# A change to a kernel

A Trainium2 kernel in Tile. Each change is traced through the code before it is run; then its result is given, and at the end why.

## The kernel

This version passes the check below. Lines that stand in the diff are not repeated here, as marked.

~~~python
# ... lines 1 to 4 stand in the diff
import concourse.tile as tile
from concourse import mybir
from concourse._compat import with_exitstack
F32 = mybir.dt.float32
F16 = mybir.dt.float16
BF16 = mybir.dt.bfloat16
AF = mybir.ActivationFunctionType
ALU = mybir.AluOpType
AX = mybir.AxisListType
PSUM = bass.MemoryType.PSUM
DRAM = bass.MemoryType.DRAM
EPS = 1e-5
H = 16
DH = 64
N = 1024
D = 512
NQB = N // 128
NPAIR = H // 2
SX = 256.0
SZ = 8.0
SW = 256.0
SK = 16.0
# ... lines 27 to 39 stand in the diff
def shape_constants():
    tok = np.arange(N)
    kaug = np.zeros((64, N), np.float32)
    kaugn = np.zeros((64, 2), np.float32)
    qaug = np.zeros((H, 17, N), np.float32)
    s = _slopes() * np.float32(256.0)
    hi = s.astype(np.float16).astype(np.float32)
    lo = s - hi
    for r in range(NQB):
        for half in range(2):
            row = 47 + 2 * r + half
            kaug[row] = (tok - 128 * r) / 16.0
            kaugn[row] = (np.array([-2, -1]) - 128 * r) / 16.0
            qaug[:, row - 47] = np.where(tok[None, :] // 128 == r, (lo if half else hi)[:, None], 0.0)
    kaug[63] = SK
    kaugn[63] = SK
    kaugn = np.tile(kaugn[:, None, :], (1, H, 1)).reshape(64, 2 * H)
    pick = np.zeros((128, NQB), np.float32)
    for row in range(128):
        if (row % 64) < 48:
            pick[row, (row % 16) // 2] = 1.0
    return {
        "kaug": kaug.astype(np.float16),
        "kaugn": kaugn.astype(np.float16),
# ... lines 64 to 81 stand in the diff
    def rows(ap, width, name):
        t = const.tile([128, width], F32, name=name)
        nc.sync.dma_start(t, ap.unsqueeze(0).to_broadcast([128, width]))
        return t
    gz = rows(norm_g, D, "gz")
    bz = rows(norm_b, D, "bz")
    gl = rows(ln_g, D, "gl")
    bl = rows(ln_b, D, "bl")
    nc.vector.tensor_scalar_mul(gz, gz, SZ)
    nc.vector.tensor_scalar_mul(bz, bz, SZ)
    qks = rows(q_scale, DH, "qks")
    kss = rows(k_scale, DH, "kss")
    nc.vector.tensor_mul(qks, qks, kss)
    nc.vector.tensor_scalar_mul(qks, qks, 8.0)
    ident = const.tile([128, 128], BF16, name="ident")
    nc.gpsimd.memset(ident, 0.0)
    nc.gpsimd.affine_select(out=ident, in_=ident, pattern=[[-1, 128]], compare_op=ALU.not_equal,
                            fill=1.0, base=0, channel_multiplier=1)
    upper = const.tile([128, 128], BF16, name="upper")
    nc.gpsimd.memset(upper, BIG)
    nc.gpsimd.affine_select(out=upper, in_=upper, pattern=[[1, 128]], compare_op=ALU.is_gt,
                            fill=0.0, base=0, channel_multiplier=-1)
# ... lines 104 to 170 stand in the diff
    qscr = [dr.tile([N, H * 128], F16, name=f"qscr{b}") for b in range(B)]
    kscr = [dr.tile([N, H * 128], F16, name=f"kscr{b}") for b in range(B)]
# ... lines 173 to 312 stand in the diff
            end = 128 * (qb + 1)
            for c0 in range(0, end, 512):
# ... lines 315 to 503 stand in the diff
    "null_kv": "L0_attn_null_kv", "Wout": "L0_attn_Wout", "ln_g": "L0_ffn_ln_g", "ln_b": "L0_ffn_ln_b",
}
def kernel(**inputs):
    import concourse.bacc as _bacc
    from concourse.bass_utils import run_bass_kernel_spmd as _run
    nc = _bacc.Bacc("TRN2", target_bir_lowering=False, num_devices=1)
    arrays, args = {}, {}
    given = {k: np.ascontiguousarray(inputs[v]) for k, v in _INS.items()}
    given.update(shape_constants())
    for name, a in given.items():
        arrays[f"in_{name}_dram"] = a
        args[name] = nc.dram_tensor(f"in_{name}_dram", a.shape, mybir.dt.from_np(a.dtype), kind="ExternalInput").ap()
    out = nc.dram_tensor("out_0_dram", given["x"].shape, F32, kind="ExternalOutput").ap()
    with tile.TileContext(nc) as tc:
        attention_block(tc, out=out, **args)
    r = _run(nc, [arrays], core_ids=[0])
    return r.results[0]["out_0_dram"]
~~~

## The check

Each version is built for the chip and then run in the instruction-level simulator with its race detector on. The run must end, and the outputs must be finite and agree with the reference within bounds. A version can fail by a data race, a semaphore race, a deadlock, NaN or inf, wrong values, a read of memory that it has not written, or a refusal by the build. The simulator fills memory that was never written with NaN and refuses most reads of bytes that still belong to an earlier tile. Tile gives a tile its slot at its first write; tiles of one tag take their slots in the order in which the code first writes them, while other ready work may be reordered; a deadlock over slots is found when the kernel is built.

## Change 1, to the kernel above

~~~diff
--- before.py
+++ after.py
@@ -1,4 +1,4 @@
-import itertools
+import collections
 import math
 import numpy as np
 import concourse.bass as bass
@@ -27,13 +27,22 @@
 SV = 16.0
 LOGSP = 9.0 * math.log(2.0)
 BIG = -1.0e30
+NBUF = 4
+PB = 4
+PFB = 3
+OFB = 2
+KQB = 4
+QNB = 3
 SKEW = 2
-POOL_LO = {(0, 2), (1, 2), (1, 5)}
-NBUF = 4
-NLN = 10
-GUARD_END = 1.0
 GLEAD = 2
+PLEAD = 5
+FLAG = 2
+GAP = 2
+FBURST = 0.2
+SLOT = 0.8
+POOL_LO = {(0, 1), (1, 1), (1, 4)}
 AUG0 = 111
+PIN = ["tensor", "scalar", "vector", "gpsimd"]
 def _slopes():
     start = 2.0 ** (-2.0 ** (-(math.log2(H) - 3)))
     return np.array([start * start**i for i in range(H)], dtype=np.float32)
@@ -64,18 +73,71 @@
         "qaug": qaug.astype(np.float16),
         "pick": pick.astype(np.float16),
     }
+class _Queue:
+    def __init__(self, tc, eng):
+        self.tc, self.eng, self.last = tc, eng, None
+    def __getattr__(self, name):
+        f = getattr(self.eng, name)
+        if not callable(f):
+            return f
+        def call(*a, **k):
+            r = f(*a, **k)
+            ins = getattr(r, "ins", None)
+            if ins is not None:
+                if self.last is not None:
+                    self.tc.add_manual_dep(
+                        ins, self.last,
+                        mybir.DependencyInfo(mybir.DependencyClass.NoSync, mybir.DependencyReason.DATA),
+                        reason="program order")
+                self.last = ins.name
+            return r
+        return call
+class InOrder:
+    def __init__(self, tc, names):
+        self._nc = tc.nc
+        for n in names:
+            setattr(self, n, _Queue(tc, getattr(tc.nc, n)))
+    def __getattr__(self, name):
+        return getattr(self._nc, name)
 @with_exitstack
 def attention_block(ctx, tc, x, norm_g, norm_b, Wq, Wkv, q_scale, k_scale, null_kv, Wout, ln_g, ln_b,
                     kaug, kaugn, qaug, pick, out):
-    nc = tc.nc
+    nc = InOrder(tc, PIN)
     B = x.shape[0]
     const = ctx.enter_context(tc.tile_pool(name="const", bufs=1))
     pa = ctx.enter_context(tc.tile_pool(name="pa", bufs=2))
     pn = ctx.enter_context(tc.tile_pool(name="pn", bufs=2))
-    pp = ctx.enter_context(tc.tile_pool(name="pp", bufs=3))
+    pp = ctx.enter_context(tc.tile_pool(name="pp", bufs=PB))
     sm = ctx.enter_context(tc.tile_pool(name="sm", bufs=4))
     dr = ctx.enter_context(tc.tile_pool(name="dr", bufs=1, space=DRAM))
     ps_p = ctx.enter_context(tc.tile_pool(name="ps_p", bufs=2, space=PSUM))
+    ps_g = ctx.enter_context(tc.tile_pool(name="ps_g", bufs=2, space=PSUM))
+    ps_s = ctx.enter_context(tc.tile_pool(name="ps_s", bufs=2, space=PSUM))
+    ps_o = ctx.enter_context(tc.tile_pool(name="ps_o", bufs=2, space=PSUM))
+    flows = []
+    gap = [1]
+    sent = collections.Counter()
+    class Flow:
+        def __init__(self, gen):
+            self.gen, self.wait, self.done = gen, 1, False
+            flows.append(self)
+        def step(self):
+            w = next(self.gen, None)
+            if w is None:
+                self.done = True
+                flows.remove(self)
+            else:
+                self.wait = w
+        def finish(self):
+            while not self.done:
+                self.step()
+    def tick():
+        for f in list(flows):
+            f.wait -= 1
+            if f.wait <= 0 and not f.done:
+                f.step()
+    def cost(n):
+        return max(27.0, n / 2.4) + 3.0
     def fl(ap):
         return ap.rearrange("p a b -> p (a b)")
     nc.scalar.preload_act_table_set("natural_log_exp_and_others")
@@ -104,67 +166,85 @@
     gmask = const.tile([128, N], BF16, name="gmask")
     nc.gpsimd.memset(gmask[:, : N - 128], 0.0)
     nc.gpsimd.tensor_copy(gmask[:, N - 128 :], upper)
-    def rsqrt(v, width, gain, tag):
+    def rsqrt(v, width, gain, tag, box):
         y = sm.tile([128, width], F32, name=tag + "y", tag=tag + "y")
         nc.scalar.activation(y, v, AF.Ln)
         nc.scalar.activation(y, y, AF.Exp, scale=-0.5)
+        yield gap[0]
         t = sm.tile([128, width], F32, name=tag + "t", tag=tag + "t")
         nc.gpsimd.tensor_tensor(t, y, y, ALU.mult)
         nc.gpsimd.tensor_tensor(t, t, v, ALU.mult)
         nc.gpsimd.tensor_scalar(t, t, -0.5 * gain, 1.5 * gain, ALU.mult, ALU.add)
         nc.gpsimd.tensor_tensor(y, y, t, ALU.mult)
-        return y
+        box.append(y)
+        yield gap[0]
     def weight(rows_, cols, name):
         return tuple(const.tile([128, rows_ // 128, cols], F16, name=name + x) for x in "hl")
-    def split_weight(w, pool, src, cols, o, chunks):
+    def split_weight(w, pool, src, cols, o, chunks, ahead):
         for c in chunks:
-            st = pool.tile([128, 512], F32, name="wst", tag="wst", bufs=6)
+            st = pool.tile([128, 512], F32, name="wst", tag="wst", bufs=7)
             nc.sync.dma_start(st, src[c * 128 : (c + 1) * 128, cols])
-            hi, lo = w[0][:, c, o : o + 512], w[1][:, c, o : o + 512]
-            nc.scalar.activation(hi, st, AF.Copy, scale=SW)
-            nc.vector.scalar_tensor_tensor(lo, st, SW, hi, ALU.mult, ALU.subtract)
+            ahead.append((w, c, o, st))
+    def split_chunk(w, c, o, st, eng):
+        hi, lo = w[0][:, c, o : o + 512], w[1][:, c, o : o + 512]
+        nc.scalar.activation(hi, st, AF.Copy, scale=SW)
+        eng.scalar_tensor_tensor(lo, st, SW, hi, ALU.mult, ALU.subtract)
     wk, wv, wq = weight(D, 1024, "wk"), weight(D, 1024, "wv"), weight(D, 1024, "wq")
     wo = weight(1024, D, "wo")
     def nulls():
         nkv = null_kv.rearrange("h (n s) d -> s (h n) d", s=2)
-        nk = pa.tile([32, DH], F32, name="nk", tag="xt")
+        nk = wp.tile([32, DH], F32, name="nk", tag="nk", bufs=2)
         nc.sync.dma_start(nk, nkv[0])
-        nsq = pa.tile([32, DH], F32, name="nsq", tag="nsq", bufs=1)
+        nsq = wp.tile([32, DH], F32, name="nsq", tag="nsq", bufs=1)
+        yield 4
         nc.vector.tensor_mul(nsq, nk, nk)
         nss = sm.tile([128, 1], F32, name="nss", tag="nss")
         nc.vector.memset(nss, 1.0)
         nc.vector.tensor_reduce(nss[:32], nsq, AX.X, ALU.add)
         nc.vector.tensor_scalar_max(nss, nss, 1e-24)
-        nrn = rsqrt(nss, 1, SK, "n")
+        box = []
+        yield from rsqrt(nss, 1, SK, "n", box)
+        nrn = box[0]
         nc.vector.tensor_scalar(nk, nk, nrn[:32, 0:1], None, ALU.mult)
-        nkf = pa.tile([32, 2, DH], F16, name="nkf", tag="nkf", bufs=1)
+        nkf = wp.tile([32, 2, DH], F16, name="nkf", tag="nkf", bufs=1)
         nc.vector.tensor_copy(nkf[:, 0], nk)
         nc.vector.tensor_tensor(nkf[:, 1], nk, nkf[:, 0], ALU.subtract)
+        yield 1
         nc.sync.dma_start_transpose(kan.unsqueeze(1), fl(nkf))
+        yield 4
         nc.sync.dma_start(kbn[0:64], kan[0:64])
         nc.sync.dma_start(kbn[64:128], kaugn)
-        nv = pa.tile([32, DH], F32, name="nv", tag="xt")
+        nv = wp.tile([32, DH], F32, name="nv", tag="nk", bufs=2)
         nc.sync.dma_start(nv, nkv[1])
-        nvf = pa.tile([32, 2, 65], F16, name="nvf", tag="nvf", bufs=1)
+        nvf = wp.tile([32, 2, 65], F16, name="nvf", tag="nvf", bufs=1)
+        yield 4
         nc.scalar.activation(nvf[:, 0, 0:64], nv, AF.Copy, scale=SV)
         nc.vector.scalar_tensor_tensor(nvf[:, 1, 0:64], nv, SV, nvf[:, 0, 0:64], ALU.mult, ALU.subtract)
         nc.vector.memset(nvf[:, 0, 64:65], 1.0)
         nc.vector.memset(nvf[:, 1, 64:65], 0.0)
+        yield 2
         nvd = dr.tile([32, 2, 65], F16, name="nvd")
         nc.sync.dma_start(nvd, nvf)
-        nvr = pa.tile([128, NPAIR, 65], F16, name="nvr", tag="nvr", bufs=1)
-        nc.vector.memset(nvr, 0.0)
-        nvs = nvd.rearrange("(p e n) s d -> e n s p d", e=2, n=2)
+        yield 4
+        nvs = nvd.rearrange("(p e n) s d -> e s n p d", e=2, n=2)
+        nvz = dr.tile([2, 4, NQB, 2, NPAIR, 65], F16, name="nvz")
+        zero = wp.tile([16, NPAIR * 65], F16, name="zero", tag="zero", bufs=1)
+        nc.vector.memset(zero, 0.0)
         for e in range(2):
             for part, s in ((0, 0), (1, 0), (2, 1)):
-                for qb in range(NQB):
-                    r0 = 64 * e + 16 * part + 2 * qb
-                    nc.sync.dma_start(nvr[r0 : r0 + 2], nvs[e, :, s])
+                for i in range(2):
+                    nc.sync.dma_start(nvz[e, part, :, i], nvs[e, s, i].unsqueeze(0).to_broadcast([NQB, NPAIR, 65]))
+            nc.sync.dma_start(nvz[e, 3].rearrange("q n p d -> (q n) (p d)"), zero)
+        yield 6
+        nvr = wp.tile([128, NPAIR, 65], F16, name="nvr", tag="nvr", bufs=1)
+        nc.sync.dma_start(nvr, nvz.rearrange("e s q n p d -> (e s q n) p d"))
         pickt = const.tile([128, NQB], F16, name="pickt")
         nc.sync.dma_start(pickt, pick)
+        yield 6
         for pr in range(NPAIR):
             nc.gpsimd.tensor_tensor(vsel[:, pr], nvr[:, pr].unsqueeze(1).to_broadcast([128, NQB, 65]),
                                     pickt.unsqueeze(2).to_broadcast([128, NQB, 65]), ALU.mult)
+            yield 2
     kan = const.tile([128, 2 * H], F16, name="kan")
     kbn = const.tile([128, 2 * H], F16, name="kbn")
     vsel = const.tile([128, NPAIR, NQB, 65], F16, name="vsel")
@@ -173,140 +253,174 @@
     vscr = [dr.tile([N, H * 129], F16, name=f"vscr{b}") for b in range(B)]
     oscr = [dr.tile([N, NPAIR * 256], F16, name=f"oscr{b}") for b in range(B)]
     base = [dr.tile([N, D], F32, name=f"base{b}") for b in range(B)]
+    nts = {}
     def norm_stats(v, tag):
         st = sm.tile([128, nc.vector.BN_STATS_DIM], F32, name=tag + "st", tag=tag + "st")
         nc.vector.bn_stats(st, v)
         mv = sm.tile([128, nc.vector.BN_AGGR_DIM], F32, name=tag + "mv", tag=tag + "mv")
         nc.vector.bn_aggr(mv, st)
         ve = sm.tile([128, 1], F32, name=tag + "ve", tag=tag + "ve")
-        nc.gpsimd.tensor_scalar(ve, mv[:, 1:2], EPS, None, ALU.add)
-        return mv, rsqrt(ve, 1, 1.0, tag)
-    def normalize(T, pl):
+        nc.vector.tensor_scalar_add(ve, mv[:, 1:2], EPS)
+        return mv, ve
+    def normalize(T, pl, lag):
         b, tt = divmod(T, NQB)
         rs = slice(tt * 128, (tt + 1) * 128)
         xt = pl.tile([128, D], F32, name="xt", tag="xt")
         nc.sync.dma_start(xt, x[b, rs])
-        yield
-        mv1, r1 = norm_stats(xt, "l1")
-        yield
+        yield 4
+        mv1, ve = norm_stats(xt, "l1")
+        yield 1
+        r1 = []
+        yield from rsqrt(ve, 1, 1.0, "l1", r1)
         xn = pl.tile([128, D], F32, name="xn", tag="xn", bufs=1)
-        nc.vector.tensor_scalar(xn, xt, mv1[:, 0:1], r1[:, 0:1], ALU.subtract, ALU.mult)
-        yield
-        mv2, r2 = norm_stats(xn, "l2")
+        nc.vector.tensor_scalar(xn, xt, mv1[:, 0:1], r1[0][:, 0:1], ALU.subtract, ALU.mult)
+        mv2, ve = norm_stats(xn, "l2")
+        yield 1
         nat = pl.tile([128, 4, D], F16, name="nat", tag="nat", bufs=1)
         nc.scalar.activation(nat[:, 0], xn, AF.Copy, scale=SX)
-        yield
+        r2 = []
+        yield from rsqrt(ve, 1, 1.0, "l2", r2)
+        z = pl.tile([128, D], F32, name="z", tag="z")
+        nc.vector.tensor_scalar(z, xn, mv2[:, 0:1], r2[0][:, 0:1], ALU.subtract, ALU.mult)
         nc.vector.scalar_tensor_tensor(nat[:, 1], xn, SX, nat[:, 0], ALU.mult, ALU.subtract)
-        z = pl.tile([128, D], F32, name="z", tag="z")
-        nc.vector.tensor_scalar(z, xn, mv2[:, 0:1], r2[:, 0:1], ALU.subtract, ALU.mult)
+        yield lag
         zg = pl.tile([128, D], F32, name="zg", tag="zg", bufs=1)
         nc.gpsimd.tensor_tensor(zg, z, gz, ALU.mult)
-        yield
+        yield lag
         nc.gpsimd.tensor_tensor(zg, zg, bz, ALU.add)
+        yield lag
         nc.scalar.copy(nat[:, 2], zg)
-        yield
+        yield 1
         nc.vector.tensor_tensor(nat[:, 3], zg, nat[:, 2], ALU.subtract)
+        yield 1
         nt = pl.tile([128, 16, 128], F16, name="nt", tag="nt")
         nc.sync.dma_start_transpose(nt, fl(nat))
         nts[T] = nt
-        yield
+        yield 1
         nc.gpsimd.tensor_tensor(z, z, gl, ALU.mult)
-        yield
+        yield lag
         nc.gpsimd.tensor_tensor(z, z, bl, ALU.add)
-        yield
+        yield lag
         nc.gpsimd.tensor_tensor(z, z, xt, ALU.add)
+        yield 2
         nc.sync.dma_start(base[b][rs], z)
-        yield
-    def project(T, nt, pools=None):
+    def normed(p, floor, gain, tag, box):
+        qn = pn.tile([128, 8, DH], F32, name="qn", tag="qn", bufs=QNB)
+        nc.scalar.copy(fl(qn), p)
+        sq = pn.tile([128, 8, DH], F32, name="sq", tag="sq", bufs=1)
+        nc.scalar.activation(sq, qn, AF.Square)
+        yield gap[0]
+        ss = sm.tile([128, 8], F32, name=tag + "ss", tag=tag + "ss")
+        nc.vector.tensor_reduce(ss, sq, AX.X, ALU.add)
+        nc.vector.tensor_scalar_max(ss, ss, floor)
+        yield gap[0]
+        rn = []
+        yield from rsqrt(ss, 8, gain, tag, rn)
+        nc.vector.tensor_tensor(qn, qn, rn[0].unsqueeze(2).to_broadcast([128, 8, DH]), ALU.mult)
+        box.append(qn)
+        yield gap[0]
+    def evac_k(p, b, rs, half):
+        box = []
+        yield from normed(p, (1e-12 * SX * SW) ** 2, SK, "k", box)
+        ko = pn.tile([128, 8, 128], F16, name="ko", tag="kqv", bufs=KQB)
+        nc.scalar.copy(ko[:, :, 0:64], box[0])
+        yield gap[0]
+        nc.gpsimd.tensor_tensor(ko[:, :, 64:128], box[0], ko[:, :, 0:64], ALU.subtract)
+        yield gap[0] + 1
+        sent["kq", b] += 1
+        nc.sync.dma_start(kscr[b][rs, half * 1024 : half * 1024 + 1024], fl(ko))
+    def evac_q(p, b, rs, half):
+        box = []
+        yield from normed(p, (1e-12 * SZ * SW) ** 2, 1.0, "q", box)
+        qn = box[0]
+        nc.gpsimd.tensor_tensor(qn, qn, qks.unsqueeze(1).to_broadcast([128, 8, DH]), ALU.mult)
+        yield gap[0] + 1
+        qo = pn.tile([128, 8, 128], F16, name="qo", tag="kqv", bufs=KQB)
+        nc.scalar.copy(qo[:, :, 64:128], qn)
+        yield gap[0]
+        nc.gpsimd.tensor_tensor(qo[:, :, 0:64], qn, qo[:, :, 64:128], ALU.subtract)
+        yield gap[0] + 1
+        sent["kq", b] += 1
+        nc.sync.dma_start(qscr[b][rs, half * 1024 : half * 1024 + 1024], fl(qo))
+    def evac_v(p, b, rs, half):
+        vo = pn.tile([128, 8, 129], F16, name="vo", tag="kqv", bufs=KQB)
+        pv = p.rearrange("p (h d) -> p h d", d=DH)
+        nc.scalar.activation(vo[:, :, 64:128], pv, AF.Copy, scale=SV / (SX * SW))
+        nc.gpsimd.memset(vo[:, :, 128:129], 1.0)
+        yield gap[0]
+        nc.vector.scalar_tensor_tensor(vo[:, :, 0:64], pv, SV / (SX * SW), vo[:, :, 64:128], ALU.mult, ALU.subtract)
+        yield gap[0]
+        sent["v", b] += 1
+        nc.sync.dma_start(vscr[b][rs, half * 8 * 129 : (half + 1) * 8 * 129], fl(vo))
+    def project(T):
         b, tt = divmod(T, NQB)
         rs = slice(tt * 128, (tt + 1) * 128)
-        def product(w, first, half):
-            pool = next(pools) if pools else ps_p
-            p = pool.tile([128, 512], F32, name="pj", tag="pj")
+        nt = nts.pop(T)
+        for half in range(2):
             cols = slice(half * 512, half * 512 + 512)
-            for c in range(4):
-                hi, lo = nt[:, first + c], nt[:, first + 4 + c]
-                if c == 2:
-                    yield
-                nc.tensor.matmul(p, hi, w[0][:, c, cols], start=(c == 0), stop=False)
-                nc.tensor.matmul(p, hi, w[1][:, c, cols], start=False, stop=False)
-                nc.tensor.matmul(p, lo, w[0][:, c, cols], start=False, stop=(c == 3))
-            yield p
-        def normed(p, floor, gain, tag):
-            qn = pn.tile([128, 8, DH], F32, name="qn", tag="qn")
-            nc.scalar.copy(fl(qn), p)
-            sq = pn.tile([128, 8, DH], F32, name="sq", tag="sq", bufs=1)
-            nc.scalar.activation(sq, qn, AF.Square)
-            ss = sm.tile([128, 8], F32, name=tag + "ss", tag=tag + "ss")
-            nc.vector.tensor_reduce(ss, sq, AX.X, ALU.add)
-            nc.gpsimd.tensor_scalar(ss, ss, floor, None, ALU.max)
-            rn = rsqrt(ss, 8, gain, tag)
-            nc.vector.tensor_tensor(qn, qn, rn.unsqueeze(2).to_broadcast([128, 8, DH]), ALU.mult)
-            return qn
-        for half in range(2):
-            hc = slice(half * 1024, half * 1024 + 1024)
-            for p in product(wk, 0, half):
-                yield
-            kn = normed(p, (1e-12 * SX * SW) ** 2, SK, "k")
-            ko = pn.tile([128, 8, 128], F16, name="ko", tag="kqv", bufs=4)
-            nc.scalar.copy(ko[:, :, 0:64], kn)
-            nc.vector.tensor_tensor(ko[:, :, 64:128], kn, ko[:, :, 0:64], ALU.subtract)
-            nc.sync.dma_start(kscr[b][rs, hc], fl(ko))
-            yield
-            for p in product(wv, 0, half):
-                yield
-            vo = pn.tile([128, 8, 129], F16, name="vo", tag="kqv", bufs=4)
-            pv = p.rearrange("p (h d) -> p h d", d=DH)
-            nc.scalar.activation(vo[:, :, 64:128], pv, AF.Copy, scale=SV / (SX * SW))
-            nc.vector.scalar_tensor_tensor(vo[:, :, 0:64], pv, SV / (SX * SW), vo[:, :, 64:128],
-                                           ALU.mult, ALU.subtract)
-            nc.gpsimd.memset(vo[:, :, 128:129], 1.0)
-            nc.sync.dma_start(vscr[b][rs, half * 8 * 129 : (half + 1) * 8 * 129], fl(vo))
-            yield
-            for p in product(wq, 8, half):
-                yield
-            qn = normed(p, (1e-12 * SZ * SW) ** 2, 1.0, "q")
-            nc.gpsimd.tensor_tensor(qn, qn, qks.unsqueeze(1).to_broadcast([128, 8, DH]), ALU.mult)
-            qo = pn.tile([128, 8, 128], F16, name="qo", tag="kqv", bufs=4)
-            nc.scalar.copy(qo[:, :, 64:128], qn)
-            nc.vector.tensor_tensor(qo[:, :, 0:64], qn, qo[:, :, 64:128], ALU.subtract)
-            nc.sync.dma_start(qscr[b][rs, hc], fl(qo))
-            yield
-    vts = {}
+            for w, first, evac in ((wk, 0, evac_k), (wv, 0, evac_v), (wq, 8, evac_q)):
+                weights_ready(w, half)
+                p = ps_p.tile([128, 512], F32, name="pj", tag="pj")
+                for c in range(4):
+                    hi, lo = nt[:, first + c], nt[:, first + 4 + c]
+                    nc.tensor.matmul(p, hi, w[0][:, c, cols], start=(c == 0), stop=False)
+                    yield cost(512)
+                    nc.tensor.matmul(p, hi, w[1][:, c, cols], start=False, stop=False)
+                    yield cost(512)
+                    nc.tensor.matmul(p, lo, w[0][:, c, cols], start=False, stop=(c == 3))
+                    if c == 3:
+                        Flow(evac(p, b, rs, half))
+                    yield cost(512)
+    vts, ofs, states, tTs = {}, {}, {}, {}
+    attended = [-1]
     def load_head(n):
         b, h = divmod(n, H)
+        while attended[0] < n - NBUF or sent["kq", b] < 4 * NQB:
+            yield 1
         pr, e = divmod(h, 2)
         cols = slice(h * 128, h * 128 + 128)
-        if e == 0:
-            vt = pk.tile([128, NQB, 258], F16, name="vt", tag="vt", bufs=2)
-            nc.sync.dma_start(vt, vscr[b][:, pr * 258 : (pr + 1) * 258].rearrange("(k p) c -> p k c", p=128))
-            vts[b, pr] = vt
         qc = pk.tile([128, N], F16, name="qc", tag="qc")
         nc.sync.dma_start_transpose(qc.unsqueeze(1), qscr[b][:, cols])
-        qg = qgs[n % NBUF]
-        nc.sync.dma_start(qg[AUG0:128], qaug[h])
-        nc.sync.dma_start(qg[0:64], qc[64:128])
         ka = pk.tile([128, N], F16, name="ka", tag="ka")
         nc.sync.dma_start_transpose(ka.unsqueeze(1), kscr[b][:, cols])
-        kb = kbs[n % NBUF]
+        qg, kb = qgs[n % NBUF], kbs[n % NBUF]
+        nc.sync.dma_start(qg[AUG0:128], qaug[h])
+        yield 3
+        nc.sync.dma_start(qg[0:64], qc[64:128])
         nc.sync.dma_start(kb[0:64], ka[0:64])
-        return ka, kb, qc, qg, vts[b, pr]
-    def guard(n, st, box):
+        states[n] = (ka, kb, qc, qg)
+    def load_values(i):
+        b, pr = divmod(i, NPAIR)
+        while sent["v", b] < 2 * NQB:
+            tick()
+        vt = pk.tile([128, NQB, 258], F16, name="vt", tag="vt", bufs=2)
+        nc.sync.dma_start(vt, vscr[b][:, pr * 258 : (pr + 1) * 258].rearrange("(k p) c -> p k c", p=128))
+        vts[i] = vt
+    def guard(n):
         b, h = divmod(n, H)
         pr, e = divmod(h, 2)
-        ka, kb, qc, qg, vt = st
+        ka, kb, qc, qg = states[n]
         sn = ps_g.tile([128, NQB, 2], F32, name="sn", tag="g")
         for qb in range(NQB):
             q = slice(qb * 128, (qb + 1) * 128)
             nc.tensor.matmul(sn[:, qb], qg[:, q], kbn[:, 2 * h : 2 * h + 2], start=True, stop=False)
             nc.tensor.matmul(sn[:, qb], qc[:, q], kan[:, 2 * h : 2 * h + 2], start=False, stop=True)
+            if qb % 4 == 3:
+                yield 8 * cost(2)
         snf = sm.tile([128, NQB, 2], F32, name="snf", tag="snf")
-        nc.vector.tensor_copy(fl(snf), fl(sn))
         m0 = sm.tile([128, NQB], F32, name="m0", tag="m0")
-        nc.vector.tensor_reduce(m0, snf, AX.X, ALU.max)
         m1 = sm.tile([128, NQB], F32, name="m1", tag="m1")
         mx = sm.tile([128, NQB], F32, name="mx", tag="mx")
-        yield
+        def null_max():
+            nc.vector.tensor_copy(fl(snf), fl(sn))
+            nc.vector.tensor_reduce(m0, snf, AX.X, ALU.max)
+            yield 1
+        Flow(null_max())
+        def reduce(g, w, mo, prev, acc):
+            junk = pp.tile([128, 512], BF16, name="junk", tag="junk", bufs=1)
+            nc.vector.tensor_tensor_reduce(junk[:, :w], g[:, :w], gmask[:, mo : mo + w], 1.0, prev,
+                                           ALU.add, ALU.max, acc)
+            yield 1
         for qb in range(NQB):
             q = slice(qb * 128, (qb + 1) * 128)
             prev = m0[:, qb : qb + 1]
@@ -315,189 +429,256 @@
                 w = min(512, end - c0)
                 g = ps_g.tile([128, 512], F32, name="g", tag="g")
                 nc.tensor.matmul(g[:, :w], qg[:, q], kb[:, c0 : c0 + w], start=True, stop=True)
-                junk = pp.tile([128, 512], BF16, name="junk", tag="junk", bufs=1)
                 acc = (mx if c0 + w == end else m1)[:, qb : qb + 1]
-                mo = N - end + c0
-                nc.vector.tensor_tensor_reduce(junk[:, :w], g[:, :w], gmask[:, mo : mo + w], 1.0, prev,
-                                               ALU.add, ALU.max, acc)
+                last = Flow(reduce(g, w, N - end + c0, prev, acc))
                 prev = acc
-                yield
-        r16 = sm.tile([128, NQB], F16, name="r16", tag="r16")
-        nc.vector.tensor_scalar(r16, mx, -1.0 / SK, LOGSP, ALU.mult, ALU.add)
-        rt = sm.tile([128, 16, NQB], F16, name="rt", tag="rt", bufs=2)
-        nc.vector.tensor_copy(rt, r16.unsqueeze(1).to_broadcast([128, 16, NQB]))
-        rT = sm.tile([128, 128], F16, name="rT", tag="rT", bufs=2)
-        nc.sync.dma_start_transpose(rT.unsqueeze(1), fl(rt))
-        nc.sync.dma_start(qg[127:128, :], rT[0:NQB])
-        tn = sm.tile([128, NQB, 2], F32, name="tn", tag="tn", bufs=2)
-        nc.vector.scalar_tensor_tensor(tn, r16.unsqueeze(2).to_broadcast([128, NQB, 2]), SK, snf, ALU.mult, ALU.add)
-        nc.scalar.activation(tn, tn, AF.Exp, scale=1.0 / SK)
-        tf = sm.tile([128, 8, 2 * NQB], F16, name="tf", tag="tf", bufs=2)
-        tv = fl(tn)
-        nc.vector.tensor_copy(tf[:, 1:8], tv.unsqueeze(1).to_broadcast([128, 7, 2 * NQB]))
-        nc.vector.tensor_tensor(tf[:, 0], tv, tf[:, 1], ALU.subtract)
-        nc.vector.tensor_copy(tf[:, 4], tf[:, 0])
-        tT = sm.tile([128, 128], F16, name="tT", tag="tT", bufs=4)
-        nc.sync.dma_start_transpose(tT.unsqueeze(1), fl(tf))
-        box.append(tT)
-        yield
-    def attend(n, st, tT):
-        b, h = divmod(n, H)
-        pr, e = divmod(h, 2)
-        ka, kb, qc, qg, vt = st
-        nr = slice(64 * e, 64 * e + 64)
-        v0 = e * 129
-        if e == 0:
-            ofs[b, pr] = pn.tile([128, NQB, 2, 2, DH], F16, name="of", tag="of")
-        of = ofs[b, pr]
-        def scores(s, kk):
-            t = max(0, kk - 4 * s)
-            w = 512 - 128 * t
-            q = slice(512 * s + 128 * t, 512 * s + 512)
-            k = slice(128 * kk, 128 * kk + 128)
-            sc = ps_s.tile([128, 512], F32, name="sc", tag="sc")
-            diag = kk >= 4 * s
-            nc.tensor.matmul(sc[:, :w], kb[:, k], qg[:, q], start=True, stop=False)
-            nc.tensor.matmul(sc[:, :w], ka[:, k], qc[:, q], start=False, stop=not diag)
-            if diag:
-                nc.tensor.matmul(sc[:, :128], upper, ident, start=False, stop=True)
-            ph = pp.tile([128, 512], F16, name="ph", tag="ph", bufs=4)
+                yield cost(w)
+        def shift():
+            last.finish()
+            rt = sm.tile([128, 16, NQB], F16, name="rt", tag="rt", bufs=2)
+            nc.vector.tensor_scalar(rt, mx.unsqueeze(1).to_broadcast([128, 16, NQB]), -1.0 / SK, LOGSP,
+                                    ALU.mult, ALU.add)
+            tn = sm.tile([128, NQB, 2], F32, name="tn", tag="tn", bufs=2)
+            nc.vector.scalar_tensor_tensor(tn, rt[:, 0].unsqueeze(2).to_broadcast([128, NQB, 2]), SK, snf,
+                                           ALU.mult, ALU.add)
+            yield 1
+            rT = sm.tile([128, 128], F16, name="rT", tag="rT", bufs=2)
+            nc.sync.dma_start_transpose(rT.unsqueeze(1), fl(rt))
+            nc.scalar.activation(tn, tn, AF.Exp, scale=1.0 / SK)
+            yield 1
+            tf = sm.tile([128, 8, 2 * NQB], F16, name="tf", tag="tf", bufs=2)
+            tv = fl(tn)
+            nc.vector.tensor_copy(tf, tv.unsqueeze(1).to_broadcast([128, 8, 2 * NQB]))
+            nc.vector.tensor_tensor(tf[:, 4 * e], tv, tf[:, 4 * e + 1], ALU.subtract)
+            yield 2
+            nc.sync.dma_start(qg[127:128, :], rT[0:NQB])
+            tT = sm.tile([128, 128], F16, name="tT", tag="tT", bufs=4)
+            nc.sync.dma_start_transpose(tT.unsqueeze(1), fl(tf))
+            tTs[n] = tT
+        Flow(shift())
+    def attention():
+        pend = []
+        def weights_of(sc, w, ph, pf, pl, pool):
             nc.scalar.activation(ph[:, :w], sc[:, :w], AF.Exp, scale=1.0 / SK)
-            pf = pp.tile([128, 512], F32, name="pf", tag="pf")
             nc.scalar.activation(pf[:, :w], sc[:, :w], AF.Exp, scale=1.0 / SK)
-            pl = pp.tile([128, 512], F16, name="pl", tag="pl", bufs=4)
-            eng = nc.gpsimd if (s, kk) in POOL_LO else nc.vector
-            eng.tensor_tensor(pl[:, :w], pf[:, :w], ph[:, :w], ALU.subtract)
-            return ph, pl
-        def values(o, s, kk, ph, pl, last):
-            t = max(0, kk - 4 * s)
-            for qb in range(t, 4):
-                c = slice(128 * (qb - t), 128 * (qb - t) + 128)
-                fin = last and qb == 3
-                nc.tensor.matmul(o[:, qb, 0:65], ph[:, c], vt[:, kk, v0 + 64 : v0 + 129], start=False, stop=False)
-                nc.tensor.matmul(o[:, qb, 0:64], ph[:, c], vt[:, kk, v0 : v0 + 64], start=False, stop=False)
-                nc.tensor.matmul(o[:, qb, 0:65], pl[:, c], vt[:, kk, v0 + 64 : v0 + 129], start=False, stop=fin)
-        def ready(o, s):
+            yield 1
+            (nc.gpsimd if pool else nc.vector).tensor_tensor(pl[:, :w], pf[:, :w], ph[:, :w], ALU.subtract)
+            yield 1
+        def ready(o, of, b, pr, e, s):
             rd = sm.tile([128, 4], F32, name="rd", tag="rd")
             nc.vector.reciprocal(rd, o[:, :, 64])
             on = pn.tile([128, 4, DH], F32, name="on", tag="on")
             nc.vector.tensor_tensor(on, o[:, :, 0:64], rd.unsqueeze(2).to_broadcast([128, 4, DH]), ALU.mult)
+            yield gap[0]
             oh = of[:, 4 * s : 4 * s + 4, 0, e]
             nc.scalar.copy(oh, on)
+            yield gap[0]
             nc.gpsimd.tensor_tensor(of[:, 4 * s : 4 * s + 4, 1, e], on, oh, ALU.subtract)
             if e == 1 and s == 1:
+                yield 2
                 dst = oscr[b][:, pr * 256 : (pr + 1) * 256]
+                sent["o", b] += 1
                 nc.sync.dma_start(dst.rearrange("(q p) c -> p q c", p=128), of.rearrange("p q s e d -> p q (s e d)"))
-        pend = []
-        def drain(keep):
-            while len(pend) > keep:
-                o, s, kk, ph, pl, last = pend.pop(0)
-                values(o, s, kk, ph, pl, last)
-                if last:
-                    ready(o, s)
-        for s in range(2):
-            o = ps_o.tile([128, 4, 65], F32, name="o", tag="o")
-            nc.tensor.matmul(fl(o), tT[nr], vsel[nr, pr, 4 * s : 4 * s + 4].rearrange("p q d -> p (q d)"),
-                             start=True, stop=False)
-            for kk in range(4 * s + 4):
-                ph, pl = scores(s, kk)
-                pend.append((o, s, kk, ph, pl, kk == 4 * s + 3))
-                drain(SKEW)
-                yield
-        drain(0)
-    ofs = {}
-    def finish(T):
+        def values():
+            flow, o, of, n, s, kk, ph, pl, vt = pend.pop(0)
+            flow.finish()
+            b, h = divmod(n, H)
+            pr, e = divmod(h, 2)
+            v0 = e * 129
+            t = max(0, kk - 4 * s)
+            last = kk == 4 * s + 3
+            for qb in range(t, 4):
+                c = slice(128 * (qb - t), 128 * (qb - t) + 128)
+                nc.tensor.matmul(o[:, qb, 0:65], ph[:, c], vt[:, kk, v0 + 64 : v0 + 129], start=False, stop=False)
+                nc.tensor.matmul(o[:, qb, 0:64], ph[:, c], vt[:, kk, v0 : v0 + 64], start=False, stop=False)
+                nc.tensor.matmul(o[:, qb, 0:65], pl[:, c], vt[:, kk, v0 + 64 : v0 + 129], start=False,
+                                 stop=last and qb == 3)
+                yield 3 * cost(65)
+            if last:
+                Flow(ready(o, of, b, pr, e, s))
+        for n in range(NS):
+            b, h = divmod(n, H)
+            pr, e = divmod(h, 2)
+            while n not in tTs:
+                yield None
+            ka, kb, qc, qg = states.pop(n)
+            vt = vts[n // 2]
+            tT = tTs.pop(n)
+            nr = slice(64 * e, 64 * e + 64)
+            if e == 0:
+                ofs[b, pr] = pn.tile([128, NQB, 2, 2, DH], F16, name="of", tag="of", bufs=OFB)
+            of = ofs[b, pr]
+            for s in range(2):
+                o = ps_o.tile([128, 4, 65], F32, name="o", tag="o")
+                nc.tensor.matmul(fl(o), tT[nr], vsel[nr, pr, 4 * s : 4 * s + 4].rearrange("p q d -> p (q d)"),
+                                 start=True, stop=False)
+                yield cost(260)
+                for kk in range(4 * s + 4):
+                    t = max(0, kk - 4 * s)
+                    w = 512 - 128 * t
+                    q = slice(512 * s + 128 * t, 512 * s + 512)
+                    k = slice(128 * kk, 128 * kk + 128)
+                    sc = ps_s.tile([128, 512], F32, name="sc", tag="sc")
+                    diag = kk >= 4 * s
+                    nc.tensor.matmul(sc[:, :w], kb[:, k], qg[:, q], start=True, stop=False)
+                    nc.tensor.matmul(sc[:, :w], ka[:, k], qc[:, q], start=False, stop=not diag)
+                    if diag:
+                        nc.tensor.matmul(sc[:, :128], upper, ident, start=False, stop=True)
+                    ph = pp.tile([128, 512], F16, name="ph", tag="ph")
+                    pf = pp.tile([128, 512], F32, name="pf", tag="pf", bufs=PFB)
+                    pl = pp.tile([128, 512], F16, name="pl", tag="pl")
+                    fw = Flow(weights_of(sc, w, ph, pf, pl, (s, kk) in POOL_LO))
+                    pend.append((fw, o, of, n, s, kk, ph, pl, vt))
+                    yield 2 * cost(w) + diag * cost(128)
+                    if len(pend) > SKEW:
+                        yield from values()
+                    if e == 0 and s == 0 and kk == 3 and n + 2 < NS:
+                        load_values(n // 2 + 1)
+            attended[0] = n
+        while pend:
+            yield from values()
+    ots = {}
+    def fetch(T):
         b, tt = divmod(T, NQB)
         rs = slice(tt * 128, (tt + 1) * 128)
         ot = pa.tile([128, 16, 128], F16, name="ot", tag="ot")
         nc.sync.dma_start_transpose(ot, oscr[b][rs])
         bs = pa.tile([128, D], F32, name="bs", tag="bs")
         nc.sync.dma_start(bs, base[b][rs])
+        ots[T] = ot, bs
+    def finish(T):
+        b, tt = divmod(T, NQB)
+        rs = slice(tt * 128, (tt + 1) * 128)
+        while sent["o", b] < NPAIR:
+            yield None
+        if T not in ots:
+            fetch(T)
+        ot, bs = ots.pop(T)
         p = ps_p.tile([128, 512], F32, name="pj", tag="pj")
         for c in range(NPAIR):
-            if c in (2, 4, 6):
-                yield
             nc.tensor.matmul(p, ot[:, 2 * c], wo[0][:, c], start=(c == 0), stop=False)
             nc.tensor.matmul(p, ot[:, 2 * c], wo[1][:, c], start=False, stop=False)
+            yield 2 * cost(512)
             nc.tensor.matmul(p, ot[:, 2 * c + 1], wo[0][:, c], start=False, stop=(c == NPAIR - 1))
+            if c == 3 and T + 1 < NT and (T + 1) % NQB:
+                fetch(T + 1)
+            if c == NPAIR - 1:
+                Flow(store(p, bs, b, rs))
+            yield cost(512)
+    def store(p, bs, b, rs):
         nc.vector.scalar_tensor_tensor(bs, p, 1.0 / (SV * SW), bs, ALU.mult, ALU.add)
+        yield 1
         nc.sync.dma_start(out[b, rs], bs)
-        yield
-    def weave(*streams):
-        live = [[g, n, 0] for g, n in streams if g is not None]
-        while live:
-            cur = min(live, key=lambda x: (x[2] + 0.5) / x[1])
-            cur[2] += 1
-            if next(cur[0], live) is live:
-                live.remove(cur)
-    def run(g):
-        for _ in g:
-            pass
-    def take(g, n):
-        for _ in range(n):
-            yield next(g, None)
-    NT = B * NQB
-    nts = {}
-    first = NQB
-    with tc.tile_pool(name="wst", bufs=2) as wp, tc.tile_pool(name="ps_1", bufs=6, space=PSUM) as ps_1:
-        pools = itertools.cycle([ps_1, ps_1, ps_1, ps_p])
-        run(normalize(0, pa))
-        for half in range(2):
-            for w, src, c0 in ((wk, Wkv, 0), (wv, Wkv, 1024), (wq, Wq, 0)):
-                split_weight(w, wp, src, slice(c0 + half * 512, c0 + half * 512 + 512), half * 512, range(4))
-                if half == 0 and w is wk:
-                    run(normalize(1, wp))
-        for T in range(first):
-            weave((project(T, nts.pop(T), pools), 18), (normalize(T + 2, (pa, wp)[T % 2]) if T + 2 <= first else None, NLN))
-            if T == 1:
-                nulls()
-            if T == 3:
-                split_weight(wo, wp, Wout, slice(0, 512), 0, range(8))
-    ps_g = ctx.enter_context(tc.tile_pool(name="ps_g", bufs=2, space=PSUM))
-    ps_s = ctx.enter_context(tc.tile_pool(name="ps_s", bufs=2, space=PSUM))
-    ps_o = ctx.enter_context(tc.tile_pool(name="ps_o", bufs=2, space=PSUM))
-    pk = ctx.enter_context(tc.tile_pool(name="pk", bufs=NBUF))
-    kbs = [pk.tile([128, N], F16, name=f"kb{i}", bufs=1) for i in range(NBUF)]
-    qgs = [pk.tile([128, N], F16, name=f"qg{i}", bufs=1) for i in range(NBUF)]
-    for i in range(NBUF):
-        nc.sync.dma_start(kbs[i][64:128], kaug)
-        nc.gpsimd.memset(qgs[i][64:128], 0.0)
-    NS = B * H
-    states, boxes = {}, {}
-    def begin(n):
-        if n < NS:
-            states[n] = load_head(n)
+    NT, NS = B * NQB, B * H
+    ahead = []
+    split_done = set()
+    def split_next():
+        w, c, o, st = ahead.pop(0)
+        split_chunk(w, c, o, st, nc.vector)
+        split_done.add((id(w), c, o))
+    def weights_ready(w, half):
+        while (id(w), 3, half * 512) not in split_done:
+            while len(split_plan) and len(ahead) < 6:
+                split_plan.pop(0)()
+            split_next()
+            tick()
+    split_plan = []
+    wst = tc.tile_pool(name="wst", bufs=2)
+    wp = wst.__enter__()
+    for half in range(2):
+        for w, src, c0 in ((wk, Wkv, 0), (wv, Wkv, 1024), (wq, Wq, 0)):
+            for c in range(4):
+                split_plan.append(lambda w=w, src=src, c0=c0, c=c, half=half: split_weight(
+                    w, wp, src, slice(c0 + half * 512, c0 + half * 512 + 512), half * 512, [c], ahead))
+    for c in range(8):
+        split_plan.append(lambda c=c: split_weight(wo, wp, Wout, slice(0, 512), 0, [c], ahead))
+    def pool_of(T):
+        return wp if T < NQB and T % 2 else pa
+    norms = {T: Flow(normalize(T, pool_of(T), 1)) for T in range(min(2, NT))}
+    OVER = object()
+    class Stream:
+        def __init__(self, gen, count, total, per, at, burst=1.0):
+            self.gen, self.count, self.total, self.per, self.at, self.burst = gen, count, total, per, at, burst
+            self.i, self.spent, self.cur = 0, 0.0, None
+        def due(self):
+            return self.at + self.per * (self.i + self.burst * min(1.0, self.spent / self.total))
+        def step(self):
+            if self.cur is None:
+                self.cur = self.gen(self.i)
+            c = next(self.cur, OVER)
+            if c is OVER:
+                self.cur, self.spent, self.i = None, 0.0, self.i + 1
+                return 0.0
+            self.spent += c or 0.0
+            return c
+        def over(self):
+            return self.i >= self.count
+    def projection(T):
+        while T not in nts:
+            tick()
+        if T + 1 < NT and T + 1 not in norms:
+            norms[T + 1] = Flow(normalize(T + 1, pool_of(T + 1), 1 if T < NQB else 2))
+        if T < NQB and T + 2 < NT and T + 2 <= NQB and T + 2 not in norms:
+            norms[T + 2] = Flow(normalize(T + 2, pool_of(T + 2), 1))
+        return project(T)
+    loaded = set()
     def guarded(n):
-        boxes[n] = []
-        return guard(n, states[n], boxes[n])
-    for n in range(GLEAD + 1):
-        begin(n)
-    def norms():
-        for T in range(first + 1, NT):
-            yield from normalize(T, pa)
-    def projections():
-        for T in range(first, NT):
-            while T not in nts:
-                next(norm)
-            yield from project(T, nts.pop(T))
-    def outputs():
-        for T in range(NT):
-            yield from finish(T)
-    norm, proj, outp = norms(), projections(), outputs()
-    for n in range(GLEAD):
-        weave((guarded(n), 14), (take(proj, 9), 9), (take(norm, NLN // 2), NLN // 2))
-    for n in range(NS):
-        begin(n + GLEAD + 1)
-        quota = 12 if n < 8 else 9
-        nq = -(-quota * NLN // 18)
-        weave(
-            (attend(n, states.pop(n), boxes.pop(n)[0]), 12),
-            (guarded(n + GLEAD) if n + GLEAD < NS else None, 14 / GUARD_END),
-            (take(proj, quota), quota),
-            (take(norm, nq), nq),
-            (take(outp, 2) if n >= 18 else None, 2),
-        )
-    run(outp)
+        for m in (n, n + 1):
+            if m < NS and m not in loaded:
+                loaded.add(m)
+                Flow(load_head(m))
+        while n not in states:
+            yield None
+        if n == 0:
+            load_values(0)
+        yield from guard(n)
+    per_attn = 2 * 4608 / 2.4 + 24 * 3 + 8 * cost(128) + 2 * cost(260) + 36 * 3 * cost(65)
+    per_guard = 4608 / 2.4 + 12 * 3 + 16 * cost(2)
+    s_proj = Stream(projection, NT, 72 * cost(512), 2.0, -16.0 - PLEAD)
+    s_guard = Stream(guarded, NS, per_guard, 1.0, -GLEAD)
+    s_attn = Stream(lambda i: attention(), 1, per_attn * NS, float(NS), 0.0)
+    s_out = Stream(finish, NT, 24 * cost(512), 2.0, 16.0 + FLAG, FBURST)
+    for _ in range(4):
+        split_plan.pop(0)()
+    fnull = Flow(nulls())
+    clock, nxt = 0.0, SLOT * 1e3
+    pk = None
+    streams = [s_attn, s_guard, s_proj, s_out]
+    while streams:
+        cur = min(streams, key=lambda z: z.due())
+        if pk is None and cur is s_guard:
+            while split_plan or ahead:
+                if split_plan:
+                    split_plan.pop(0)()
+                split_next()
+            fnull.finish()
+            gap[0] = GAP
+            wst.__exit__(None, None, None)
+            pk = ctx.enter_context(tc.tile_pool(name="pk", bufs=NBUF))
+            kbs = [pk.tile([128, N], F16, name=f"kb{i}", bufs=1) for i in range(NBUF)]
+            qgs = [pk.tile([128, N], F16, name=f"qg{i}", bufs=1) for i in range(NBUF)]
+            for i in range(NBUF):
+                nc.sync.dma_start(kbs[i][64:128], kaug)
+                nc.gpsimd.memset(qgs[i][64:128], 0.0)
+        c = cur.step()
+        if c is None:
+            rest = [z for z in streams if z is not cur]
+            cur = min(rest, key=lambda z: z.due()) if rest else cur
+            c = cur.step()
+            if c is None:
+                tick()
+                c = 0.0
+        clock += c
+        while clock >= nxt:
+            tick()
+            nxt += SLOT * 1e3
+            if pk is None and split_plan:
+                split_plan.pop(0)()
+            if pk is None and ahead:
+                split_next()
+        streams = [z for z in streams if not z.over()]
+    while flows:
+        tick()
 _INS = {
     "x": "L0_attn_x", "norm_g": "L0_attn_norm_g", "norm_b": "L0_attn_norm_b", "Wq": "L0_attn_Wq",
     "Wkv": "L0_attn_Wkv", "q_scale": "L0_attn_q_scale", "k_scale": "L0_attn_k_scale",
~~~

### Trace

1. Hunks in order.
- Constants: NBUF 4, PB 4, PFB 3, OFB 2, KQB 4, QNB 3, GAP 2.
- `InOrder` and `_Queue`: a NoSync edge for each instruction on tensor, scalar, vector and gpsimd. All four PSUM pools open at the start.
- `rsqrt`, `nulls` and the evacuations become generators and, like `normalize`, are stepped by `tick()`. `nulls` moves to `wp` and gains the DRAM tile `nvz`.
- `load_head` is gated on `attended` and `sent`; `load_values` is new (tag vt, 2 slots).
- `guard`: `null_max`, `reduce` and `shift` become flows; `tf` is filled differently.
- `attention`: one generator, with `pend` carried across heads.
- `fetch`, `finish`, `store`, and a new driver that closes `wst` and opens `pk` at the first guard step.

2. PSUM. Tags pj, g, sc and o have 2 slots each, padded to a bank: 8 banks of 8.

3. The pin. `add_manual_dep(ins, self.last, ...)` passes the new instruction and the previous name. The signature is `(from_inst, to_inst.name, ...)`, which does not settle which end waits. The call's shape fits: an instruction, then a name. With the intended direction each engine runs in traced order, so a slot wait deadlocks if the slot is freed only by a reader that is traced later on that engine or that waits for something traced later on it. Steps 4 to 8 test this. The sync queue is not in PIN.

4. pj, first phase (gap 1). cost(512) = 216.3 ns and a tick is 800 ns, so a product of 12 matmuls spans 2596 ns, about 3.2 ticks. A flow takes its first step at the next tick. `normed` reads `p` only in `nc.scalar.copy(fl(qn), p)`, at step 1. `evac_v` reads `pv` at step 1 and again after `yield gap[0]`, at tick 2 (tick 3 with gap 2). The slot is wanted again two products later, after one full product of 3.2 ticks. With gap 2 the guard and attention streams only lengthen that interval. The readers are traced first.

5. Are split weights traced before use? `weights_ready` loops until `(id(w), 3, half*512)` is in `split_done`, and chunks pop in order, so c = 0..2 precede it. `ahead` stays at 6 or below against `bufs=7`: each tick adds one chunk and splits one. Any of `wo` still left would be drained by `while split_plan or ahead` before `wst` closes.

6. Closing `wst`. The guard is due at -2. Projection T is due from -21 + 2T to -19 + 2T, so T = 0..8 are done and T = 9 is half traced. `wp` serves T = 1, 3, 5, 7 only. `normalize(7)` sets `nts[7]` before projection 7, and its tail takes four more ticks, while projection 7 alone spans about 19. `fnull.finish()` runs before `__exit__`. No `wp` tile is requested or read after the close.

7. Tag g. `Flow(null_max())` is created, and the first `g` matmul follows with no yield, taking the second slot. The next `g` wants the slot of `sn`, whose reader runs at the next tick. If that matmul is traced before the tick, PE stalls until VectorE runs `tensor_copy(fl(snf), fl(sn))`. Does that close a cycle? VectorE would have to be held earlier by something traced later on PE. Its earlier instructions read PE results traced earlier, and its outputs `snf`, `m0`, `junk` are SBUF tiles with VectorE readers or none. The tick steps flows in creation order: `null_max`, then the reduces. The same holds for g(j+2) waiting on reduce(j). The read of `prev` (m0, or m1 for qb ≥ 4) follows its writer in list order. In `shift`, `last.finish()` finds earlier reduces already stepped, since they precede it in `flows`. The `not f.done` test covers the removed flow. `last` and `mx` are closure values of a finished generator and stay fixed.

8. Attention slots. `ph` and `pl` have 4 slots, `pf` 3, `sc` 2. `pend` reaches 3, then `values()` pops the oldest with `flow.finish()`. So scores kk+2 is traced before values(kk). It needs sc(kk) released by the two Exp activations, whose outputs need ph(kk-4) free (values(kk-4), traced earlier) and pf(kk-3) free (its subtract, finished at values(kk-3)). Is the Exp order kept? `flow.finish()` forces the oldest flow only, so first writes follow kk. Tag o: the matmul into o(n, 1) needs o(n-1, 1) released. `ready` for it is created at the second `values()` of (n, 0), about two score steps of work before; its VectorE reads may be traced late but depend only on earlier PE work. For o(n+1, 0), the holder o(n, 0) finished early in s = 1.

9. Late readers of reused buffers. `attended[0] = n` is set with two entries pending; those use `ph`, `pl`, `vt`, not `ka`, `kb`, `qc`, `qg`. `load_head(m)` rewrites `qgs[m % 4]` only when `attended[0] >= m - 4`, after all score matmuls of head m-4. For m = 0..3 the gate is -1 < m - 4, false. `load_values(n//2 + 1)` at kk = 3 reuses the slot of pair n//2 - 1. Its pending values were popped at kk = 0 and 1. `vts[0]` is set in `guarded(0)`. For n = 14 the load of pair 8 ticks until `sent["v", 1]` is 16: projection 15 ends at time 11, before attention reaches 14. `sent` is raised in the same step as the DMA, so the reads are traced after the writes.

10. New data paths. `nvz[e, part, qb, i]` flattens to row 64e + 16·part + 2qb + i, the old r0 + n. Part 3 is written from `zero` (16 rows × 520), so all 128 rows are written. `nvs[e, s, i]` is [8, 65], broadcast on the source side; the Trainium skill, "DMA: Bandwidth & Descriptors", allows a repeated source. `tf`: all 8 groups get hi, then group 4e gets lo = tv − tf[4e+1]. `tT[nr]` reads groups 4e..4e+3: lo, hi, hi, hi against v parts hi, hi, lo, zero, as before. `rt[:, 0]` holds the fp16 shift that r16 held. GpSimd operands in `evac_k`, `evac_q`, `evac_v` (`vo` memset) are SBUF.

11. `finish`. With no `sent["o", b]` it yields None. The driver steps another stream, which may also yield None and then ticks. At the end `rest` is empty and `cur.step()` yields None, followed by a tick, so `ready` completes. `store` reads `p` at the next tick; pj is shared with projection only until time 11, and output starts at 18. ot and bs have 2 slots with one prefetch.

12. SBUF. `pk` is unchanged at four 2 KiB tags. Growth is pf the same, qn +2 KiB, wst +2 KiB, with the null tiles moved to `wp` (about 3 KiB). The total is not formed here; the tuned buffer constants point to a tight budget.

13. Weighing. No certain fault was found. Possible ones, in order: a build-time deadlock from pinned order with tag-shared slots (kqv, qn, the `sm` tags, where first writes from overlapping flows must follow code order), the edge direction in `add_manual_dep`, and SBUF space. The riskiest new access is the rewrite of `qgs[n % NBUF]` and `kbs[n % NBUF]`, closed by `while attended[0] < n - NBUF`. The forecast is a pass, with deadlock the main alternative.

Verdict before the run: it passes the check (chance of passing: 62 in 100).

### Result

The version passed the check.

## Why change 1 passed

A near version produced NaN or inf:

~~~text
NonfiniteError: oscr7_154 has 32768 nan elements, 12.5%
~~~

From that version to this one (the hunks that bear on the fault; 9 others are left out):

~~~diff
--- before.py
+++ after.py
@@ -118,4 +117,5 @@
     flows = []
     gap = [1]
+    sent = collections.Counter()
     class Flow:
         def __init__(self, gen):
@@ -478,5 +478,5 @@
                 yield 2
                 dst = oscr[b][:, pr * 256 : (pr + 1) * 256]
-                CNT[b,'o']=CNT.get((b,'o'),0)+1
+                sent["o", b] += 1
                 nc.sync.dma_start(dst.rearrange("(q p) c -> p q c", p=128), of.rearrange("p q s e d -> p q (s e d)"))
         def values():
@@ -551,4 +550,6 @@
         b, tt = divmod(T, NQB)
         rs = slice(tt * 128, (tt + 1) * 128)
+        while sent["o", b] < NPAIR:
+            yield None
         if T not in ots:
             fetch(T)
@@ -609,5 +610,5 @@
                 self.cur, self.spent, self.i = None, 0.0, self.i + 1
                 return 0.0
-            self.spent += c
+            self.spent += c or 0.0
             return c
         def over(self):
~~~

The weakest place is the read of `oscr[b][rs]` in `fetch`. The rule comes from the code and the message: Tile orders a read after the writes traced before it, so a read traced ahead of its write gets no wait.

A row block of `oscr` holds 128 × 2048 = 262144 elements. The message's 32768 NaN, 12.5%, equal 128 × 256, the columns of one head pair. The message names `oscr7`, not the pair; likely it is pair 7 of the last batch, with B = 8.

That pair's store is the last step of the flow `ready`, 7 ticks after its creation (1 + 2 + 2 + 2). For earlier batches `finish` is due at 16b + 18, while the batch's attention ends at 16b + 16, and two further heads supply the ticks. After the last head only `s_out` remains, with at most one tile of 24 × 216.3 = 5192 ns, about 6.5 ticks, before the next `fetch`. The near version had no gate there.

`while sent["o", b] < NPAIR: yield None` holds `fetch` until all 8 stores are traced, because `sent["o", b] += 1` runs in the same step as the DMA. The prefetch stays inside the batch through `(T + 1) % NQB`. Behaviour on a chip: not run.

The trace in hindsight. Step 11 decided it through the `sent["o", b]` gate, though step 13 ranked the `qgs` rewrite as riskiest rather than the `oscr` read.

Step 11 is false in "pj is shared with projection only until time 11". That guessed B = 2, a shape not printed. `oscr7` shows B ≥ 8, so NT ≥ 64 and projection runs to at least -21 + 2 × 64 = 107. It shares tag pj with `finish` from 18 onward, which step 4 did not trace.

Step 6 miscounts in "its tail takes four more ticks". After `nts[T] = nt` the yields are 1, lag, lag and 2 with lag 1, so the tail takes five ticks. That is still well inside the 19 ticks of projection 7. Step 12's "four 2 KiB tags" leaves out `vt`, which `pk` also holds before and after the change.

Step 3 rested on an unsettled edge direction and step 12 on a total that was not formed. The pass settles, for the build and simulator, the slot deadlock including shared pj, the pinning and SBUF space.

To carry over. When a change traces producers as delayed flows and consumers by a due-time schedule, check for each DRAM scratch read that a gate forces its stores to be traced first. Run the last batch by hand, where other streams have ended and no longer supply ticks.
